# A change to a kernel

A Trainium2 kernel in raw Bass. Each change is traced through the code before it is run; then its result is given, and at the end why.

## The inputs

From the reference program:

~~~python
kernel_name = 'mk_seq_preln_d1_jaxref_r4_95ad8f'
~~~

The reference program's inputs, by name, type and shape:

~~~text
L0_attn_hidden_states: float32 [1, 2048, 512]
L0_attn_Wq: float32 [512, 512]
L0_attn_Wk: float32 [512, 512]
L0_attn_Wv: float32 [512, 512]
L0_attn_Wb: float32 [512, 8]
L0_attn_conv_q: float32 [512, 4]
L0_attn_conv_k: float32 [512, 4]
L0_attn_conv_v: float32 [512, 4]
L0_attn_norm_w: float32 [64]
L0_attn_Wo: float32 [512, 512]
L0_ffn_gate_w: float32 [16, 512]
L0_ffn_expert_up_w: float32 [16, 704, 512]
L0_ffn_expert_down_w: float32 [16, 512, 352]
L0_ffn_shared_up_w: float32 [1408, 512]
L0_ffn_shared_down_w: float32 [512, 704]
~~~

## The kernel

This version passes the check below. Parts that the changes do not touch are left out, as marked.

~~~python
from contextlib import ExitStack
import concourse.bass as bass
from concourse import mybir
F32 = mybir.dt.float32
I32 = mybir.dt.int32
ALU = mybir.AluOpType
ACT = mybir.ActivationFunctionType
AX = mybir.AxisListType
P = 128
T, D = 2048, 512
H, DH = 8, 64
NT = T // P
DC = D // P
HH = H // 2
TAPS = 4
HALO = TAPS - 1
LEVELS = 6
E = 16
LN_EPS, L2_EPS, RMS_EPS = 1e-5, 1e-6, 1e-5
T_STARTS = 4
T_UPDATES = 4 * (LEVELS - 1) + 2
def t_updates(k, hf):
    return 4 * (k - 1) + (2 * hf + 2 if k < LEVELS else hf + 1)
class Tile:
    def __init__(self, v, par):
        self.v, self.par = v, par
def wait_tile(eng, sem, tile, per_tile=1, k=None):
    k = per_tile if k is None else k
    eng.wait_ge(sem, tile.v * per_tile + k)
def wait_before(eng, sem, tile, per_tile=1, back=1):
    if isinstance(tile.v, int) and tile.v < back:
        return
    eng.wait_ge(sem, (tile.v - (back - 1)) * per_tile)
class Chain:
    def __init__(self, eng, sem, per_tile):
        self.eng, self.sem, self.n, self.k = eng, sem, per_tile, 0
    def begin(self, tile):
        assert self.k in (0, self.n), (self.k, self.n)
        self.tile, self.k = tile, 0
        self.started = not (isinstance(tile.v, int) and tile.v == 0)
    def done(self, ins):
        ins.then_inc(self.sem, 1)
        self.k += 1
        return self.k
    def wait(self, k=None):
        k = self.k if k is None else k
        if k or self.started:
            self.eng.wait_ge(self.sem, self.tile.v * self.n + k)
def run_tiles(eng, step):
    a, b = (lambda v: Tile(v, 0)), (lambda v: Tile(v, 1))
    step(None, a(0), None)
    step(a(0), b(1), None)
    step(b(1), a(2), a(0))
    with eng.Fori(2, NT - 2, 2) as i:
        step(a(i), b(i + 1), b(i - 1))
        step(b(i + 1), a(i + 2), a(i))
    step(a(NT - 2), b(NT - 1), b(NT - 3))
    step(b(NT - 1), None, a(NT - 2))
    step(None, None, b(NT - 1))
def attention(nc, es, x_d, wq_d, wk_d, wv_d, wb_d, cq_d, ck_d, cv_d, nw_d, wo_d, gw_d, xall, x2nT, lg, stat2, xs_d):
    def sb(name, shape, dt=F32):
        return es.enter_context(nc.sbuf_tensor(name, shape, dt))
    def sem(name):
        return es.enter_context(nc.semaphore(name))
    ident = sb("ident", [P, P])
    causal = sb("causal", [P, P])
    xor_i, xor_j = sb("xor_i", [P, P], I32), sb("xor_j", [P, P], I32)
    dist = sb("dist", [P, P])
    dist_lo, dist_up = sb("dist_lo", [P, P]), sb("dist_up", [P, P])
    ge_a, ge_b = sb("ge_a", [P, P]), sb("ge_b", [P, P])
    m_lo = sb("m_lo", [P, LEVELS, P], I32)
    m_up = sb("m_up", [P, LEVELS, P], I32)
    nhalf = sb("nhalf", [P, 16])
    w3 = sb("w3", [P, 3, DC, D])
    wb = sb("wb", [P, DC, H])
# ... lines 76 to 92 left out
    nkb = sb("nkb", [P, D])
    vb = [sb(f"vb{i}", [P, D]) for i in range(2)]
    QT, KT, KBT = ([sb(f"{n}{i}", [P, DC, P]) for i in range(2)] for n in ("QT", "KT", "KBT"))
    AT, Ti, TiT, Ys, PT = ([sb(f"{n}{i}", [P, HH, P]) for i in range(2)] for n in ("AT", "Ti", "TiT", "Ys", "PT"))
    S = sb("S", [P, HH * DH])
    R, U = sb("R", [P, 2, HH, DH]), sb("U", [P, 2, HH, DH])
    osb, osq, on = sb("osb", [P, D]), sb("osq", [P, D]), sb("on", [P, D])
    so, ro = sb("so", [P, H]), sb("ro", [P, H])
    oT = sb("oT", [P, DC, P])
    st2, mv2, r2, ve2 = sb("st2", [P, 6]), sb("mv2", [P, 2]), sb("r2", [P, 1]), sb("ve2", [P, 1])
    x2n = sb("x2n", [P, D])
    x2g = sb("x2g", [P, DC, P])
    zeros = sb("zeros", [P, D])
    def bank(name):
        return es.enter_context(nc.psum_tensor(name, [P, D], F32))
    pY, pZ, pZT = ([bank(f"{n}{i}") for i in range(2)] for n in ("pY", "pZ", "pZT"))
    pF = [bank(f"pF{i}") for i in range(2)]
    s_zero, s_zeroed, s_stat = sem("zeros_ready"), sem("slots_zeroed"), sem("stat2_kept")
    (s_xload, s_wload, s_wo, s_iota, s_const, s_masks, s_wos, s_S0,
     s_stats, s_r1, s_xn, s_xTp, s_xnT, s_proj, s_raw, s_conv, s_sil, s_bp, s_th, s_beta, s_nbeta,
     s_tokp, s_tok, s_sq, s_vb, s_ss, s_rqk, s_knorm, s_back, s_qkT,
     s_D1, s_AT, s_T0, s_PT, s_Y, s_Ys, s_Z, s_T, s_Rp, s_R, s_Up, s_U, s_Op, s_O, s_Sp, s_S,
     s_so, s_ro, s_on, s_oTp, s_oT, s_yp, s_x2, s_r2, s_x2n, s_x2Tp, s_x2nT, s_lgp, s_lg,
     c_dF, c_dD, c_dB, c_aF, c_init) = (sem(n) for n in (
# ... lines 117 to 124 left out
        "dve_front", "dve_delta", "dve_back", "act_front", "init_chain"))
    def heads(ap):
        return ap.rearrange("p (h d) -> p h d", d=DH)
    def mats(ap):
        return ap.rearrange("p (h n) -> p h n", n=P)
    def over_heads(ap):
        return ap.unsqueeze(2).to_broadcast([P, H, DH])
    def by_half(buf, hf):
        return buf[:, :].rearrange("p (n f d) -> p f n d", f=2, d=DH)[:, hf]
    def settle(eng):
        eng.nop(nofuse=True)
        eng.wait_ge(s_const, 5)
    def over_mats(ap):
        return ap.unsqueeze(1).to_broadcast([P, HH, P])
    with nc.Block() as block:
        @block.sync
        def _(sp):
            xv = x_d.rearrange("b (t p) d -> p (b t) d", p=P)
            for g in range(4):
                sp.dma_start(xall[:, 4 * g:4 * g + 4, :], xv[:, 4 * g:4 * g + 4, :]).then_inc(s_xload, 16)
                if g == 0:
                    for i, w in enumerate((wq_d, wk_d, wv_d)):
                        sp.dma_start(w3[:, i], w.rearrange("(c p) n -> p c n", p=P)).then_inc(s_wload, 16)
                    sp.dma_start(wb[:, :, :], wb_d.rearrange("(c p) n -> p c n", p=P)).then_inc(s_wload, 16)
                    for i, w in enumerate((cq_d, ck_d, cv_d)):
                        sp.dma_start(cw[:, DC * i:DC * i + DC, :], w.rearrange("(c p) n -> p c n", p=P))\
                          .then_inc(s_wload, 16)
            for i in range(2):
                sp.dma_start(nw[DH * i:DH * i + DH, :], nw_d.rearrange("(p o) -> p o", o=1)).then_inc(s_wo, 16)
            sp.dma_start(wo[:, :, :], wo_d.rearrange("(c p) n -> p c n", p=P)).then_inc(s_wo, 16)
            sp.dma_start(gw[:, :, :], gw_d.rearrange("(c p) n -> p c n", p=P)).then_inc(s_wo, 16)
            rows = xs_d.rearrange("(p r) d -> p r d", p=P)
            R4 = rows.shape[1] // 4
            sp.wait_ge(s_zero, 1)
            for i in range(4):
                sp.dma_start(rows[:, R4 * i:R4 * (i + 1), :], zeros[:, :].unsqueeze(1).to_broadcast([P, R4, D]))\
                  .then_inc(s_zeroed, 16)
            sp.wait_ge(s_zeroed, 16 * 4)
        @block.gpsimd
        def _(pool):
            pool.memset(ident[:, :], 0.0).then_inc(s_const, 1)
            pool.memset(causal[:, :], 1.0).then_inc(s_const, 1)
            pool.memset(nhalf[:, :], -0.5).then_inc(s_const, 1)
# ... lines 168 to 179 left out
            def rstd1(t):
                wait_tile(pool, s_stats, t)
                wait_before(pool, s_xn, t)
                pool.tensor_tensor(r1[:, :], ve1[:, :], nhalf[:, 0:1], ALU.pow).then_inc(s_r1, 1)
# ... lines 184 to 198 left out
            def o_rnorm(t):
                wait_tile(pool, s_so, t)
                wait_before(pool, s_on, t)
                pool.tensor_tensor(ro[:, :], so[:, :], nhalf[:, 0:H], ALU.pow).then_inc(s_ro, 1)
            def rstd2(t):
                wait_tile(pool, s_x2, t, 2)
                wait_before(pool, s_stat, t, 2)
                pool.tensor_tensor(r2[:, :], ve2[:, :], nhalf[:, 0:1], ALU.pow).then_inc(s_r2, 1)
            def step(t, nxt, prev):
                if nxt:
                    rstd1(nxt)
                if prev:
                    o_rnorm(prev)
                    rstd2(prev)
                if nxt:
                    qk_norms(nxt)
            run_tiles(pool, step)
        @block.scalar
        def _(act):
            cf = Chain(act, c_aF, 3)
            def xT_copy(t):
                wait_tile(act, s_xTp, t)
                wait_before(act, s_bp, t)
                act.activation(xnT[:, :, :], mats(pF[0][:, :]), ACT.Copy).then_inc(s_xnT, 1)
            def raw_copy(t, i):
                if i == 0:
# ... lines 225 to 244 left out
            def tok_copy(t, i):
                wait_tile(act, s_tokp, t, 3, i + 1)
                wait_before(act, s_knorm, t, 3)
                act.activation(tok[:, i, :], pF[(1, 0)[i]][:, :], ACT.Copy).then_inc(s_tok, 1)
                wait_before(act, s_ss, t, 2)
                act.activation(sq[:, i, :], pF[(1, 0)[i]][:, :], ACT.Square).then_inc(s_sq, 1)
            def back_copy(t, i):
                dst = (QT, KT, KBT)[i][t.par]
                wait_tile(act, s_back, t, 3, i + 1)
                wait_before(act, s_Op, t, back=2)
                act.activation(dst[:, :, :], mats(pF[i % 2][:, :]), ACT.Copy,
                               scale=DH ** -0.5 if i == 0 else 1.0).then_inc(s_qkT, 1)
            def at_copy(t, hf):
                wait_tile(act, s_D1, t, 2, hf + 1)
                wait_before(act, s_Z, t, 12)
                wait_before(act, s_T0, t, T_STARTS)
                act.activation(AT[hf][:, :, :], mats(pZ[hf][:, :]), ACT.Copy).then_inc(s_AT, 1)
            def y_copy(t, k, hf):
                wait_tile(act, s_Y, t, 2 * LEVELS, 2 * k - 1 + hf)
                if k > 1:
                    wait_tile(act, s_Z, t, 2 * LEVELS, 2 * k - 3 + hf)
                else:
                    wait_before(act, s_Z, t, 2 * LEVELS)
                if k < LEVELS:
                    act.activation(Ys[hf][:, :, :], mats(pY[hf][:, :]), ACT.Copy).then_inc(s_Ys, 1)
                else:
                    act.activation(Ys[hf][DH:P, :, 0:DH], mats(pY[hf][DH:P, :])[:, :, 0:DH], ACT.Copy)\
                       .then_inc(s_Ys, 1)
            def u_copy(t):
                wait_tile(act, s_Up, t)
                wait_before(act, s_Sp, t)
                act.activation(U[:, :, :, :], pZT[0][:, :].rearrange("p (f n d) -> p f n d", f=2, d=DH), ACT.Copy)\
                   .then_inc(s_U, 1)
# ... lines 278 to 284 left out
            def oT_copy(t):
                wait_tile(act, s_oTp, t)
                wait_before(act, s_yp, t)
                act.activation(oT[:, :, :], mats(pF[1][:, :]), ACT.Copy).then_inc(s_oT, 1)
            def x2T_copy(t):
                wait_tile(act, s_x2Tp, t)
                wait_before(act, s_lgp, t)
                act.activation(x2g[:, :, :], mats(pF[0][:, :]), ACT.Copy).then_inc(s_x2nT, 1)
                act.activation(x2nT[:, :, bass.ts(t.v, P)], mats(pF[0][:, :]), ACT.Copy).then_inc(s_x2nT, 1)
            def step(t, nxt, prev):
                if t:
                    at_copy(t, 0)
                    at_copy(t, 1)
                for k in range(1, LEVELS + 1):
                    if t:
                        y_copy(t, k, 0)
                        y_copy(t, k, 1)
                    if nxt:
                        if k == 1:
                            xT_copy(nxt)
                            raw_copy(nxt, 0)
                        elif k == 2:
                            raw_copy(nxt, 1)
                            raw_copy(nxt, 2)
                        elif k == 3:
                            tanh(nxt)
                            silu(nxt, 0)
                        elif k == 4:
                            silu(nxt, 1)
                            tok_copy(nxt, 0)
                        elif k == 5:
                            silu(nxt, 2)
                            tok_copy(nxt, 1)
                    if prev:
                        if k == 3:
                            oT_copy(prev)
                        elif k == 6:
                            x2T_copy(prev)
                if t:
                    u_copy(t)
                    o_copy(t)
                if nxt:
                    for i in range(3):
                        back_copy(nxt, i)
            run_tiles(act, step)
        @block.tensor
        def _(pe):
            def xT(t):
# ... lines 333 to 377 left out
            def gram(t, hf):
                if hf == 0:
                    wait_tile(pe, s_qkT, t, 3)
                    wait_before(pe, s_O, t, 4)
                    wait_before(pe, s_S, t)
                q, k, kb = QT[t.par], KT[t.par], KBT[t.par]
                for n in range(HH):
                    rows, cols = slice(DH * hf, DH * hf + DH), slice(n * P, (n + 1) * P)
                    pe.matmul(pZ[hf][:, cols], k[rows, n, :], kb[rows, n, :], start=True, stop=True)
                    pe.matmul(pY[hf][:, cols], kb[rows, n, :], k[rows, n, :], start=True, stop=True)
                    mm = pe.matmul(pZT[hf][:, cols], k[rows, n, :], q[rows, n, :], start=True, stop=True)
                mm.then_inc(s_D1, 1)
            def level_y(t, k, hf):
                if k == 1:
                    wait_tile(pe, s_AT, t, 2, hf + 1)
                    wait_tile(pe, s_T0, t, T_STARTS, 2 * hf + 2)
                else:
                    wait_tile(pe, s_Ys, t, 2 * LEVELS, 2 * k - 3 + hf)
                    wait_tile(pe, s_T, t, T_UPDATES, t_updates(k - 1, hf))
                if k == LEVELS:
                    settle(pe)
                for n in range(HH):
                    if k < LEVELS:
                        mm = pe.matmul(pY[hf][:, n * P:(n + 1) * P], AT[hf][:, n, :], Ti[hf][:, n, :],
                                       start=True, stop=True)
                    else:
                        mm = pe.matmul(pY[hf][DH:P, n * P:n * P + DH], AT[hf][0:DH, n, DH:P], Ti[hf][0:DH, n, 0:DH],
                                       start=True, stop=True)
                mm.then_inc(s_Y, 1)
            def level_z(t, k, hf):
                wait_tile(pe, s_Ys, t, 2 * LEVELS, 2 * k - 1 + hf)
                if k == 1:
                    wait_tile(pe, s_PT, t, 2, hf + 1)
                if k == LEVELS:
                    settle(pe)
                for n in range(HH):
                    cols = slice(n * P, (n + 1) * P)
                    if k < LEVELS:
                        pe.matmul(pZ[hf][:, cols], TiT[hf][:, n, :], Ys[hf][:, n, :], start=True, stop=True)
                        mm = pe.matmul(pZT[hf][:, cols], Ys[hf][:, n, :], TiT[hf][:, n, :], start=True, stop=True)
                    else:
                        mm = pe.matmul(pZT[hf][0:DH, n * P + DH:(n + 1) * P], Ys[hf][DH:P, n, 0:DH],
                                       TiT[hf][DH:P, n, DH:P], start=True, stop=True)
                mm.then_inc(s_Z, 1)
            def state_out(t):
                wait_tile(pe, s_Ys, t, 2 * LEVELS)
                if isinstance(t.v, int) and t.v == 0:
                    pe.wait_ge(s_S0, 1)
                else:
# ... lines 427 to 488 left out
                mm.then_inc(s_lgp, 1)
            pe.wait_ge(s_wload, 7 * 16)
            pe.wait_ge(s_const, 5)
            def step(t, nxt, prev):
                if t:
                    gram(t, 0)
                    gram(t, 1)
                for k in range(1, LEVELS + 1):
                    if t:
                        level_y(t, k, 0)
                        level_y(t, k, 1)
                        level_z(t, k, 0)
                    if k == 1 and nxt:
                        xT(nxt)
                    if k == 2 and nxt:
                        project(nxt, 1)
                    if k == 3 and nxt:
                        betas(nxt)
                    if k == 4:
                        if prev:
                            out_proj(prev, nxt)
                    if k == 5 and nxt:
                        to_tokens_k(nxt, prev)
                    if k == 6 and prev:
                        x2T(prev, nxt)
                    if t:
                        level_z(t, k, 1)
                    if k == 1 and nxt:
                        project(nxt, 0)
                    if k == 2 and nxt:
                        project(nxt, 2)
                    if k == 3 and prev:
                        oT_turn(prev, nxt)
                    if k == 4 and nxt:
                        to_tokens_q(nxt, prev)
                    if k == 5 and nxt:
                        to_tokens(nxt, 2)
                    if k == 6 and prev:
                        gate(prev, nxt)
                if t:
                    state_out(t)
                    solve(t)
                    outputs(t)
                if nxt:
                    for i in range(3):
                        if i == 0 and prev:
                            wait_tile(pe, s_x2nT, prev, 2)
                        if i == 1 and prev:
                            wait_tile(pe, s_lg, prev)
                        to_channels(nxt, i)
# ... lines 539 to 546 left out
            run_tiles(pe, step)
        @block.vector
        def _(dve):
            fr, de, ba = Chain(dve, c_dF, 2 + 6 * 6 + 2), Chain(dve, c_dD, 4), Chain(dve, c_dB, 3)
            dve.memset(S[:, :], 0.0).then_inc(s_S0, 1)
            dve.memset(raw[:, :, P:P + HALO], 0.0).then_inc(s_S0, 1)
            dve.memset(zeros[:, :], 0.0).then_inc(s_zero, 1)
            dve.wait_ge(s_iota, 2)
            dve.tensor_tensor(xor_j[:, :], xor_i[:, :], xor_j[:, :], ALU.bitwise_xor).then_inc(s_masks, 1)
            dve.wait_ge(s_masks, 1)
            dve.tensor_copy(dist[:, :], xor_j[:, :]).then_inc(s_masks, 1)
            dve.wait_ge(s_const, 7)
            n = 0
            for src, dst in ((dist_lo, m_lo), (dist_up, m_up)):
                for k in range(LEVELS):
                    if n:
                        dve.wait_ge(c_init, n)
                    dve.tensor_scalar(ge_a[:, :], src[:, :], float(2 ** k), None, ALU.is_ge).then_inc(c_init, 1)
                    dve.tensor_scalar(ge_b[:, :], src[:, :], float(2 ** (k + 1)), None, ALU.is_ge).then_inc(c_init, 1)
                    n += 2
                    dve.wait_ge(c_init, n)
                    dve.tensor_tensor(dst[:, k, :], ge_a[:, :], ge_b[:, :], ALU.subtract).then_inc(c_init, 1)
                    n += 1
            dve.wait_ge(c_init, n)
            dve.wait_ge(s_wload, 7 * 16)
            dve.wait_ge(s_wo, 4 * 16)
            for c in range(DC):
                dve.tensor_scalar(wo[:, c, :], wo[:, c, :], nw[:, 0:1], None, ALU.mult).then_inc(s_wos, 1)
            def ln1_stats(t):
                fr.begin(t)
                if isinstance(t.v, int) and t.v < 2:
                    dve.wait_ge(s_xload, 16 if t.v == 0 else 4 * 16)
                fr.wait(0)
                wait_before(dve, s_xn, t)
                settle(dve)
# ... lines 582 to 632 left out
            def start_t(t, hf):
                if hf == 0:
                    de.begin(t)
                wait_before(dve, s_Up, t)
                wait_before(dve, s_Op, t)
                if hf == 0:
                    wait_before(dve, s_T, t, T_UPDATES)
                a = de.done(dve.tensor_copy(Ti[hf][:, :, :], over_mats(ident[:, :])))
                b = de.done(dve.tensor_copy(TiT[hf][:, :, :], over_mats(ident[:, :])))
                wait_tile(dve, s_D1, t, 2, hf + 1)
                dve.tensor_tensor(PT[hf][:, :, :], mats(pZT[hf][:, :]), over_mats(causal[:, :]), ALU.mult)\
                   .then_inc(s_PT, 1)
                de.wait(b)
                settle(dve)
                dve.copy_predicated(Ti[hf][:, :, :], over_mats(m_lo[:, 0, :]), mats(pY[hf][:, :])).then_inc(s_T0, 1)
                wait_tile(dve, s_AT, t, 2, hf + 1)
                settle(dve)
                dve.copy_predicated(TiT[hf][:, :, :], over_mats(m_up[:, 0, :]), AT[hf][:, :, :]).then_inc(s_T0, 1)
            def update_t(t, k, hf):
                wait_tile(dve, s_Z, t, 2 * LEVELS, 2 * k - 1 + hf)
                if k == 1:
                    wait_tile(dve, s_T0, t, T_STARTS, 2 * hf + 2)
                else:
                    wait_tile(dve, s_T, t, T_UPDATES, t_updates(k - 1, hf))
                if k < LEVELS:
                    settle(dve)
                    dve.copy_predicated(Ti[hf][:, :, :], over_mats(m_lo[:, k, :]), mats(pZ[hf][:, :]))\
                       .then_inc(s_T, 1)
                    dve.copy_predicated(TiT[hf][:, :, :], over_mats(m_up[:, k, :]), mats(pZT[hf][:, :]))\
                       .then_inc(s_T, 1)
                else:
                    dve.tensor_copy(TiT[hf][0:DH, :, DH:P], mats(pZT[hf][0:DH, :])[:, :, DH:P]).then_inc(s_T, 1)
            def make_r(t):
                wait_tile(dve, s_vb, t)
                wait_before(dve, s_Up, t)
                for hf in range(2):
                    wait_tile(dve, s_Rp, t, 2, hf + 1)
                    dve.tensor_tensor(R[:, hf], heads(pY[hf][:, 0:HH * DH]), by_half(vb[t.par], hf), ALU.add)\
                       .then_inc(s_R, 1)
# ... lines 672 to 711 left out
            def step(t, nxt, prev):
                if nxt:
                    ln1_stats(nxt)
                if prev:
                    o_sums(prev)
                if t:
                    start_t(t, 0)
                    start_t(t, 1)
                if nxt:
                    make_xn(nxt)
                if prev:
                    make_on(prev)
                for k in range(1, LEVELS + 1):
                    for hf in range(2):
                        if t:
                            update_t(t, k, hf)
                        if nxt and 2 <= k <= 4:
                            conv(nxt, k - 2, hf)
                        if k == 3 and hf == 1 and nxt:
                            betas(nxt)
                        if k == 4 and hf == 1 and prev:
                            make_x2(prev)
                        if k == 5 and hf == 0:
                            if nxt:
                                sums(nxt, 0)
                        if k == 5 and hf == 1:
                            if nxt:
                                sums(nxt, 1)
                                make_vb(nxt)
                            if prev:
                                make_x2n(prev)
                        if k == 6 and hf == 1 and prev:
                            logits(prev)
                if t:
                    make_r(t)
                    update_s(t)
            run_tiles(dve, step)
I = 352
IC = [P, P, I - 2 * P]
G, TOPG, K = 4, 2, 4
NE = E + 2
NQ = 80
assert NQ == K * T // P + E
NS = 3
UPW = DC * 2 * I
DNW = len(IC) * D
def routing(nc, es, lg, wsel, pos, qslot, qexp, tiles_to):
    def sb(name, shape, dt=F32):
        return es.enter_context(nc.sbuf_tensor(name, shape, dt))
# ... lines 761 to 764 left out
    before, ones = sb("before", [P, P]), sb("ones", [P, P])
# ... lines 766 to 771 left out
    pre = es.enter_context(nc.psum_tensor("pre", [P, NT * E], F32))
    tot = es.enter_context(nc.psum_tensor("tot", [P, NT * E], F32))
    s_z, s_e, s_d, s_k, s_sel, s_cnt = (es.enter_context(nc.semaphore(n)) for n in (
# ... lines 775 to 779 left out
        def _(act):
            act.wait_ge(s_z, 1)
            act.activation(z[:, :, :], z[:, :, :], ACT.Exp).then_inc(s_e, 1)
        @block.gpsimd
        def _(pool):
            pool.memset(before[:, :], 1.0).then_inc(s_k, 1)
            pool.memset(ones[:, :], 1.0).then_inc(s_k, 1)
            pool.iota(qi[:, :], pattern=[[1, NQ]], base=0, channel_multiplier=0,
                      allow_small_or_imprecise_dtypes=True).then_inc(s_k, 1)
            pool.wait_ge(s_k, 3)
            pool.affine_select(out=before[:, :], in_=before[:, :], compare_op=ALU.is_gt, fill=0.0,
                               base=0, pattern=[[1, P]], channel_multiplier=-1).then_inc(s_k, 1)
        @block.tensor
        def _(pe):
            pe.wait_ge(s_k, 4)
            pe.wait_ge(s_sel, 1)
            flat = sel[:, :, :].rearrange("p t e -> p (t e)")
            pe.matmul(pre[:, :], before[:, :], flat, start=True, stop=True).then_inc(s_cnt, 1)
            pe.matmul(tot[:, :], ones[:, :], flat, start=True, stop=True).then_inc(s_cnt, 1)
# ... lines 799 to 877 left out
def experts(nc, es, wup_d, wdn_d, xs_d, ys_d, xall, x2nT, stat2, wsel, pos, qslot, qexp, tiles_to, out):
    N = 512
    NG = T // N
    TPG = N // P
    def sb(name, shape, dt=F32):
        return es.enter_context(nc.sbuf_tensor(name, shape, dt))
    def sem(name):
        return es.enter_context(nc.semaphore(name))
    w = sb("w", [P, NS, UPW + DNW])
    ident = sb("ident2", [P, P])
# ... lines 888 to 896 left out
    def bank(n):
        return es.enter_context(nc.psum_tensor(n, [P, N], F32))
# ... lines 899 to 911 left out
    UPS, DNS = NG * len(IC), NG * TPG
# ... lines 913 to 925 left out
    def first(q):
        return isinstance(q, int) and q == 0
# ... lines 928 to 936 left out
        def _(sp):
            xv = xs_d.rearrange("(q p) d -> q p d", p=P)
            yv = ys_d.rearrange("(q p) d -> q p d", p=P)
            sp.wait_ge(s_scat, 16 * NT * K)
            for q in range(2):
                sp.dma_start(xs[q][:, :], xv[q]).then_inc(s_xl[q], 16)
            def body(q, par):
                if not (isinstance(q, int) and q >= NQ - 2):
                    sp.wait_ge(s_xTp, q + 1)
                    sp.dma_start(xs[par][:, :], xv[q + 2]).then_inc(s_xl[par], 16)
                if not first(q):
                    sp.wait_ge(s_y, q)
                    sp.dma_start(yv[q - 1], y[1 - par][:, :]).then_inc(s_ys[1 - par], 16)
            run_slots(sp, body)
            ov = out.rearrange("b (t p) d -> p (b t) d", p=P)
            for i in range(NG):
                sp.wait_ge(s_comb, (i + 1) * TPG)
                sp.dma_start(ov[:, TPG * i:TPG * i + TPG, :], xall[:, TPG * i:TPG * i + TPG, :]).then_inc(s_out, 16)
            sp.wait_ge(s_out, 16 * NG)
        @block.gpsimd
        def _(pool):
            def load(s, expert):
                b = s % NS
                pool.dma_start(w[:, b, 0:UPW].rearrange("p (c n) -> p c n", c=DC),
                               wup_d[expert].rearrange("(c p) n -> p c n", p=P)).then_inc(s_w, 16)
                pool.dma_start(w[:, b, UPW:UPW + 2 * D].rearrange("p (c n) -> p c n", c=2),
                               wdn_d[expert, 0:2 * P, :].rearrange("(c p) n -> p c n", p=P)).then_inc(s_w, 16)
                pool.dma_start(w[0:IC[2], b, UPW + 2 * D:UPW + DNW], wdn_d[expert, 2 * P:I, :]).then_inc(s_w, 16)
            load(0, E)
            pool.memset(ident[:, :], 0.0).then_inc(s_id, 1)
            pool.wait_ge(s_id, 1)
            pool.affine_select(out=ident[:, :], in_=ident[:, :], compare_op=ALU.not_equal, fill=1.0,
                               base=0, pattern=[[-1, P]], channel_multiplier=1).then_inc(s_id, 1)
            for i in range(NT):
                pool.wait_ge(s_x2n, i + 1)
                for j in range(K):
                    pool.indirect_dma_start(out=xs_d[:, :], out_offset=bass.IndirectOffsetOnAxis(
                        ap=pos[:, i, j:j + 1], axis=0), in_=x2n[:, i, :], in_offset=None).then_inc(s_scat, 16)
                if i in (1, 3):
                    s = (i + 1) // 2
                    pool.wait_ge(s_w, 48 * s)
                    load(s, s - 1)
            for s in range(NS, NE):
                pool.wait_ge(s_w, 48 * s)
                if s == NS:
                    pool.wait_ge(s_sdn, DNS)
                else:
                    done = pool.value_load(tiles_to[0:1, s - NS - 1:s - NS], min_val=1, max_val=NQ)
                    pool.wait_ge(s_yp, done)
                    pool.nop(nofuse=True)
                    pool.wait_ge(s_id, 2)
                load(s, s - 1 if s <= E else E + 1)
            for par in range(2):
                pool.wait_ge(s_ys[par], 16 * NQ // 2)
            for i in range(NT):
                if i >= 2:
                    pool.wait_ge(s_comb, i - 1)
                for j in range(K):
                    pool.indirect_dma_start(out=gath[i % 2][:, j, :], out_offset=None, in_=ys_d[:, :],
                                            in_offset=bass.IndirectOffsetOnAxis(ap=pos[:, i, j:j + 1], axis=0))\
                        .then_inc(s_gath[i % 2], 16)
        @block.scalar
        def _(act):
            def shared(half):
                for u in range(UPS):
                    m = IC[u % 3]
                    n = UPS * half + u
                    wait_pos(act, s_sa, n - 1)
                    act.wait_ge(s_sup, n + 1)
                    act.activation(ssg[u % 2][0:m, :], pG[u % 2][0:m, :], ACT.Silu).then_inc(s_ssg, 1)
            def turned_rows(q, par):
                act.wait_ge(s_xTp, q + 1)
                wait_pos(act, s_up, q - 1)
                act.activation(xsT[par][:, :, :], pX[:, :].rearrange("p (c n) -> p c n", c=DC), ACT.Copy)\
                   .then_inc(s_xT, 1)
            def body(q, par):
                if first(q):
                    turned_rows(0, 0)
                if not first(q):
                    act.wait_ge(s_aTp, q)
                    wait_pos(act, s_yp, q - 1)
                    act.activation(aT[:, 0:2, :], pA[:, 0:2 * P].rearrange("p (c n) -> p c n", c=2), ACT.Copy)\
                       .then_inc(s_aT, 1)
                    act.activation(aT[0:IC[2], 2, :], pA[0:IC[2], 2 * P:3 * P], ACT.Copy).then_inc(s_aT, 1)
                if not last(q):
                    turned_rows(q + 1, 1 - par)
                if not end(q):
                    act.wait_ge(s_gp, q + 1)
                    wait_pos(act, s_a, q)
                    act.activation(g[:, :], pG[0][:, 0:I], ACT.Silu).then_inc(s_g, 1)
                if not first(q):
                    act.wait_ge(s_yp, q)
                    if not (isinstance(q, int) and q < 3):
                        act.wait_ge(s_ys[1 - par], (q - 1 - (1 - par)) * 8)
                    act.activation(y[1 - par][:, :], pYq[:, :], ACT.Copy).then_inc(s_y, 1)
            shared(0)
            run_slots(act, body)
            shared(1)
# ... lines 1035 to 1167 left out
def program(nc, x, wq, wk, wv, wb, cq, ck, cv, nw, wo, gw, wup, wdn, out):
    with ExitStack() as es:
        xall = es.enter_context(nc.sbuf_tensor("xall", [P, NT, D], F32))
        x2nT = es.enter_context(nc.sbuf_tensor("x2nT", [P, DC, T], F32))
        lg = es.enter_context(nc.sbuf_tensor("lg", [P, NT, E], F32))
        stat2 = es.enter_context(nc.sbuf_tensor("stat2", [P, NT, 2], F32))
        wsel = es.enter_context(nc.sbuf_tensor("wsel", [P, NT, K], F32))
        pos = es.enter_context(nc.sbuf_tensor("pos", [P, NT, K], I32))
        qslot = es.enter_context(nc.sbuf_tensor("qslot", [1, NQ], I32))
        qexp = es.enter_context(nc.sbuf_tensor("qexp", [1, NQ], I32))
        tiles_to = es.enter_context(nc.sbuf_tensor("tiles_to", [1, E], I32))
        xs_d = nc.dram_tensor("slot_rows", (NQ * P, D), F32, kind="Internal").ap()
        ys_d = nc.dram_tensor("slot_results", (NQ * P, D), F32, kind="Internal").ap()
# ... lines 1181 to 1186 left out
_INS = ['L0_attn_hidden_states', 'L0_attn_Wq', 'L0_attn_Wk', 'L0_attn_Wv', 'L0_attn_Wb', 'L0_attn_conv_q',
        'L0_attn_conv_k', 'L0_attn_conv_v', 'L0_attn_norm_w', 'L0_attn_Wo']
def kernel(**inputs):
# ... lines 1190 to 1201 left out
    for n, a in laid.items():
        a = np.ascontiguousarray(a)
        arrays[f"in_{n}"] = a
        args.append(nc.dram_tensor(f"in_{n}", a.shape, mybir.dt.from_np(a.dtype), kind="ExternalInput").ap())
    args.append(nc.dram_tensor("out_0", (1, T, D), F32, kind="ExternalOutput").ap())
# ... lines 1207 to 1210 left out
~~~

## The check

Each version is built for the chip and then run in the instruction-level simulator with its race detector on. The run must end, and the outputs must be finite and agree with the reference within bounds. A version can fail by a data race, a semaphore race, a deadlock, NaN or inf, wrong values, a read of memory that it has not written, or a refusal by the build. The simulator fills memory that was never written with NaN and refuses most reads of bytes that still belong to an earlier tile.

## Change 1, to the kernel above

~~~diff
--- before.py
+++ after.py
@@ -17,10 +17,16 @@
 LEVELS = 6
 E = 16
 LN_EPS, L2_EPS, RMS_EPS = 1e-5, 1e-6, 1e-5
+B = 32
+BLOCKS = P // B
 T_STARTS = 4
-T_UPDATES = 4 * (LEVELS - 1) + 2
-def t_updates(k, hf):
-    return 4 * (k - 1) + (2 * hf + 2 if k < LEVELS else hf + 1)
+T_SIGNALS = {1: 2, 2: 2, 3: 2, 4: 2, 5: 3, 6: 1}
+T_UPDATES = 2 * sum(T_SIGNALS.values())
+Y_SIGNALS = {1: 1, 2: 1, 3: 1, 4: 1, 5: 2, 6: 1}
+Y_COPIES = 2 * sum(Y_SIGNALS.values())
+def through(signals, k, hf, n=None):
+    n = signals[k] if n is None else n
+    return 2 * sum(signals[i] for i in range(1, k)) + signals[k] * hf + n
 class Tile:
     def __init__(self, v, par):
         self.v, self.par = v, par
@@ -65,11 +71,13 @@
     ident = sb("ident", [P, P])
     causal = sb("causal", [P, P])
     xor_i, xor_j = sb("xor_i", [P, P], I32), sb("xor_j", [P, P], I32)
-    dist = sb("dist", [P, P])
-    dist_lo, dist_up = sb("dist_lo", [P, P]), sb("dist_up", [P, P])
-    ge_a, ge_b = sb("ge_a", [P, P]), sb("ge_b", [P, P])
-    m_lo = sb("m_lo", [P, LEVELS, P], I32)
-    m_up = sb("m_up", [P, LEVELS, P], I32)
+    scratch = sb("scratch", [P, 5, P])
+    dist, dist_lo, dist_up, ge_a, ge_b = (scratch[:, i] for i in range(5))
+    zeros = scratch[:, 0:D // P].rearrange("p c n -> p (c n)")
+    dist_st = sb("dist_st", [P, B])
+    m_lo = sb("m_lo", [P, LEVELS - 1, B], I32)
+    m_up = sb("m_up", [P, LEVELS - 1, P], I32)
+    ident_st = sb("ident_st", [P, B])
     nhalf = sb("nhalf", [P, 16])
     w3 = sb("w3", [P, 3, DC, D])
     wb = sb("wb", [P, DC, H])
@@ -93,7 +101,13 @@
     nkb = sb("nkb", [P, D])
     vb = [sb(f"vb{i}", [P, D]) for i in range(2)]
     QT, KT, KBT = ([sb(f"{n}{i}", [P, DC, P]) for i in range(2)] for n in ("QT", "KT", "KBT"))
-    AT, Ti, TiT, Ys, PT = ([sb(f"{n}{i}", [P, HH, P]) for i in range(2)] for n in ("AT", "Ti", "TiT", "Ys", "PT"))
+    TiT, PT = ([sb(f"{n}{i}", [P, HH, P]) for i in range(2)] for n in ("TiT", "PT"))
+    AB, A5 = ([sb(f"{n}{i}", [P, HH, P]) for i in range(2)] for n in ("AB", "A5"))
+    A6 = [sb(f"A6_{i}", [DH, HH, DH]) for i in range(2)]
+    Tst, Yst, ZTs = ([sb(f"{n}{i}", [P, HH, B]) for i in range(2)] for n in ("Tst", "Yst", "ZTs"))
+    Y5 = [sb(f"Y5_{i}", [P, HH, P]) for i in range(2)]
+    Y6 = [sb(f"Y6_{i}", [P, HH, DH]) for i in range(2)]
+    T64 = [sb(f"T64_{i}", [DH, HH, DH]) for i in range(2)]
     S = sb("S", [P, HH * DH])
     R, U = sb("R", [P, 2, HH, DH]), sb("U", [P, 2, HH, DH])
     osb, osq, on = sb("osb", [P, D]), sb("osq", [P, D]), sb("on", [P, D])
@@ -102,11 +116,11 @@
     st2, mv2, r2, ve2 = sb("st2", [P, 6]), sb("mv2", [P, 2]), sb("r2", [P, 1]), sb("ve2", [P, 1])
     x2n = sb("x2n", [P, D])
     x2g = sb("x2g", [P, DC, P])
-    zeros = sb("zeros", [P, D])
     def bank(name):
         return es.enter_context(nc.psum_tensor(name, [P, D], F32))
     pY, pZ, pZT = ([bank(f"{n}{i}") for i in range(2)] for n in ("pY", "pZ", "pZT"))
     pF = [bank(f"pF{i}") for i in range(2)]
+    s_AB, s_st, s_T64, s_clear = sem("AB_ready"), sem("A_stack_psum"), sem("T64_ready"), sem("cleared")
     s_zero, s_zeroed, s_stat = sem("zeros_ready"), sem("slots_zeroed"), sem("stat2_kept")
     (s_xload, s_wload, s_wo, s_iota, s_const, s_masks, s_wos, s_S0,
      s_stats, s_r1, s_xn, s_xTp, s_xnT, s_proj, s_raw, s_conv, s_sil, s_bp, s_th, s_beta, s_nbeta,
@@ -127,6 +141,12 @@
         return ap.rearrange("p (h d) -> p h d", d=DH)
     def mats(ap):
         return ap.rearrange("p (h n) -> p h n", n=P)
+    def stack(ap):
+        return ap[:, 0:HH * B].rearrange("p (h n) -> p h n", n=B)
+    def over_blocks(ap):
+        return ap.unsqueeze(2).to_broadcast([P, HH, BLOCKS, B])
+    def blocks(ap):
+        return ap.rearrange("p h (b n) -> p h b n", n=B)
     def over_heads(ap):
         return ap.unsqueeze(2).to_broadcast([P, H, DH])
     def by_half(buf, hf):
@@ -136,6 +156,8 @@
         eng.wait_ge(s_const, 5)
     def over_mats(ap):
         return ap.unsqueeze(1).to_broadcast([P, HH, P])
+    def over_stack(ap):
+        return ap.unsqueeze(1).to_broadcast([P, HH, B])
     with nc.Block() as block:
         @block.sync
         def _(sp):
@@ -157,7 +179,7 @@
             R4 = rows.shape[1] // 4
             sp.wait_ge(s_zero, 1)
             for i in range(4):
-                sp.dma_start(rows[:, R4 * i:R4 * (i + 1), :], zeros[:, :].unsqueeze(1).to_broadcast([P, R4, D]))\
+                sp.dma_start(rows[:, R4 * i:R4 * (i + 1), :], zeros.unsqueeze(1).to_broadcast([P, R4, D]))\
                   .then_inc(s_zeroed, 16)
             sp.wait_ge(s_zeroed, 16 * 4)
         @block.gpsimd
@@ -204,11 +226,24 @@
                 wait_tile(pool, s_x2, t, 2)
                 wait_before(pool, s_stat, t, 2)
                 pool.tensor_tensor(r2[:, :], ve2[:, :], nhalf[:, 0:1], ALU.pow).then_inc(s_r2, 1)
+            def t64_blocks(t, hf):
+                wait_tile(pool, s_T, t, T_UPDATES, through(T_SIGNALS, 4, hf))
+                wait_before(pool, s_Z, t, 2 * LEVELS)
+                settle(pool)
+                for b in range(2):
+                    rows = slice(B * b, B * b + B)
+                    pool.tensor_copy(T64[hf][rows, :, B * b:B * b + B], Tst[hf][rows, :, :]).then_inc(s_T64, 1)
+            pool.wait_ge(s_clear, 2 * 4)
             def step(t, nxt, prev):
                 if nxt:
                     rstd1(nxt)
                 if prev:
                     o_rnorm(prev)
+                if t:
+                    t64_blocks(t, 0)
+                    t64_blocks(t, 1)
+                    wait_tile(pool, s_T64, t, 2 * 2)
+                if prev:
                     rstd2(prev)
                 if nxt:
                     qk_norms(nxt)
@@ -254,21 +289,33 @@
                 wait_before(act, s_Op, t, back=2)
                 act.activation(dst[:, :, :], mats(pF[i % 2][:, :]), ACT.Copy,
                                scale=DH ** -0.5 if i == 0 else 1.0).then_inc(s_qkT, 1)
-            def at_copy(t, hf):
+            def ab_copy(t, hf):
                 wait_tile(act, s_D1, t, 2, hf + 1)
-                wait_before(act, s_Z, t, 12)
+                wait_before(act, s_Z, t, 2 * LEVELS)
                 wait_before(act, s_T0, t, T_STARTS)
-                act.activation(AT[hf][:, :, :], mats(pZ[hf][:, :]), ACT.Copy).then_inc(s_AT, 1)
+                for b in range(BLOCKS):
+                    rows = slice(B * b, B * b + B)
+                    act.activation(AB[hf][rows, :, rows], mats(pZ[hf][rows, :])[:, :, rows], ACT.Copy).then_inc(s_AB, 1)
+            def a56_copy(t, hf):
+                wait_before(act, s_Z, t, 2 * LEVELS)
+                for b in (0, 2):
+                    rows, cols = slice(B * b, B * b + B), slice(B * b + B, B * b + 2 * B)
+                    act.activation(A5[hf][rows, :, cols], mats(pZ[hf][rows, :])[:, :, cols], ACT.Copy).then_inc(s_AT, 1)
+                act.activation(A6[hf][:, :, :], mats(pZ[hf][0:DH, :])[:, :, DH:P], ACT.Copy).then_inc(s_AT, 1)
             def y_copy(t, k, hf):
                 wait_tile(act, s_Y, t, 2 * LEVELS, 2 * k - 1 + hf)
                 if k > 1:
                     wait_tile(act, s_Z, t, 2 * LEVELS, 2 * k - 3 + hf)
                 else:
                     wait_before(act, s_Z, t, 2 * LEVELS)
-                if k < LEVELS:
-                    act.activation(Ys[hf][:, :, :], mats(pY[hf][:, :]), ACT.Copy).then_inc(s_Ys, 1)
+                if k < 5:
+                    act.activation(Yst[hf][:, :, :], stack(pY[hf][:, :]), ACT.Copy).then_inc(s_Ys, 1)
+                elif k == 5:
+                    for b in (1, 3):
+                        rows, cols = slice(B * b, B * b + B), slice(B * (b - 1), B * b)
+                        act.activation(Y5[hf][rows, :, cols], stack(pY[hf][rows, :]), ACT.Copy).then_inc(s_Ys, 1)
                 else:
-                    act.activation(Ys[hf][DH:P, :, 0:DH], mats(pY[hf][DH:P, :])[:, :, 0:DH], ACT.Copy)\
+                    act.activation(Y6[hf][DH:P, :, :], mats(pY[hf][DH:P, :])[:, :, 0:DH], ACT.Copy)\
                        .then_inc(s_Ys, 1)
             def u_copy(t):
                 wait_tile(act, s_Up, t)
@@ -293,12 +340,15 @@
                 act.activation(x2nT[:, :, bass.ts(t.v, P)], mats(pF[0][:, :]), ACT.Copy).then_inc(s_x2nT, 1)
             def step(t, nxt, prev):
                 if t:
-                    at_copy(t, 0)
-                    at_copy(t, 1)
+                    ab_copy(t, 0)
+                    ab_copy(t, 1)
                 for k in range(1, LEVELS + 1):
                     if t:
                         y_copy(t, k, 0)
                         y_copy(t, k, 1)
+                        if k == 1:
+                            a56_copy(t, 0)
+                            a56_copy(t, 1)
                     if nxt:
                         if k == 1:
                             xT_copy(nxt)
@@ -326,6 +376,7 @@
                 if nxt:
                     for i in range(3):
                         back_copy(nxt, i)
+            act.wait_ge(s_clear, 2 * 4)
             run_tiles(act, step)
         @block.tensor
         def _(pe):
@@ -384,43 +435,57 @@
                 for n in range(HH):
                     rows, cols = slice(DH * hf, DH * hf + DH), slice(n * P, (n + 1) * P)
                     pe.matmul(pZ[hf][:, cols], k[rows, n, :], kb[rows, n, :], start=True, stop=True)
-                    pe.matmul(pY[hf][:, cols], kb[rows, n, :], k[rows, n, :], start=True, stop=True)
                     mm = pe.matmul(pZT[hf][:, cols], k[rows, n, :], q[rows, n, :], start=True, stop=True)
                 mm.then_inc(s_D1, 1)
+            def stack_a(t, hf):
+                wait_tile(pe, s_AB, t, 2 * BLOCKS, BLOCKS * (hf + 1))
+                for n in range(HH):
+                    mm = pe.matmul(pY[hf][:, n * B:(n + 1) * B], AB[hf][:, n, :], ident_st[:, :], start=True, stop=True)
+                mm.then_inc(s_st, 1)
             def level_y(t, k, hf):
                 if k == 1:
-                    wait_tile(pe, s_AT, t, 2, hf + 1)
                     wait_tile(pe, s_T0, t, T_STARTS, 2 * hf + 2)
                 else:
-                    wait_tile(pe, s_Ys, t, 2 * LEVELS, 2 * k - 3 + hf)
-                    wait_tile(pe, s_T, t, T_UPDATES, t_updates(k - 1, hf))
+                    wait_tile(pe, s_Ys, t, Y_COPIES, through(Y_SIGNALS, k - 1, hf))
+                    wait_tile(pe, s_T, t, T_UPDATES, through(T_SIGNALS, k - 1, hf, 1))
+                if k == 5:
+                    wait_tile(pe, s_AT, t, 2 * 3, 3 * (hf + 1))
+                if k == LEVELS:
+                    wait_tile(pe, s_T64, t, 2 * 2, 2 * (hf + 1))
+                    settle(pe)
+                for n in range(HH):
+                    if k < LEVELS:
+                        mm = pe.matmul(pY[hf][:, n * B:(n + 1) * B], (AB if k < 5 else A5)[hf][:, n, :],
+                                       Tst[hf][:, n, :], start=True, stop=True)
+                    else:
+                        mm = pe.matmul(pY[hf][DH:P, n * P:n * P + DH], A6[hf][:, n, :], T64[hf][:, n, :],
+                                       start=True, stop=True)
+                mm.then_inc(s_Y, 1)
+            def level_z(t, k, hf):
+                wait_tile(pe, s_Ys, t, Y_COPIES, through(Y_SIGNALS, k, hf))
+                if k == 1:
+                    wait_tile(pe, s_PT, t, 2, hf + 1)
+                else:
+                    wait_tile(pe, s_T, t, T_UPDATES, through(T_SIGNALS, k - 1, hf))
                 if k == LEVELS:
                     settle(pe)
                 for n in range(HH):
-                    if k < LEVELS:
-                        mm = pe.matmul(pY[hf][:, n * P:(n + 1) * P], AT[hf][:, n, :], Ti[hf][:, n, :],
+                    if k < 5:
+                        mm = pe.matmul(pZT[hf][:, n * B:(n + 1) * B], TiT[hf][:, n, :], Yst[hf][:, n, :],
+                                       start=True, stop=True)
+                    elif k == 5:
+                        pe.matmul(pZ[hf][:, n * B:(n + 1) * B], TiT[hf][:, n, :], Y5[hf][:, n, 0:B],
+                                  start=True, stop=True)
+                        mm = pe.matmul(pZT[hf][:, n * 2 * B:(n + 1) * 2 * B].rearrange("p (g m) -> p g m", g=2),
+                                       Y5[hf][:, n, :],
+                                       TiT[hf][:, n, :].rearrange("p (g o m) -> p g o m", g=2, o=2)[:, :, 1],
                                        start=True, stop=True)
                     else:
-                        mm = pe.matmul(pY[hf][DH:P, n * P:n * P + DH], AT[hf][0:DH, n, DH:P], Ti[hf][0:DH, n, 0:DH],
-                                       start=True, stop=True)
-                mm.then_inc(s_Y, 1)
-            def level_z(t, k, hf):
-                wait_tile(pe, s_Ys, t, 2 * LEVELS, 2 * k - 1 + hf)
-                if k == 1:
-                    wait_tile(pe, s_PT, t, 2, hf + 1)
-                if k == LEVELS:
-                    settle(pe)
-                for n in range(HH):
-                    cols = slice(n * P, (n + 1) * P)
-                    if k < LEVELS:
-                        pe.matmul(pZ[hf][:, cols], TiT[hf][:, n, :], Ys[hf][:, n, :], start=True, stop=True)
-                        mm = pe.matmul(pZT[hf][:, cols], Ys[hf][:, n, :], TiT[hf][:, n, :], start=True, stop=True)
-                    else:
-                        mm = pe.matmul(pZT[hf][0:DH, n * P + DH:(n + 1) * P], Ys[hf][DH:P, n, 0:DH],
+                        mm = pe.matmul(pZT[hf][0:DH, n * P + DH:(n + 1) * P], Y6[hf][DH:P, n, :],
                                        TiT[hf][DH:P, n, DH:P], start=True, stop=True)
                 mm.then_inc(s_Z, 1)
             def state_out(t):
-                wait_tile(pe, s_Ys, t, 2 * LEVELS)
+                wait_tile(pe, s_Ys, t, Y_COPIES)
                 if isinstance(t.v, int) and t.v == 0:
                     pe.wait_ge(s_S0, 1)
                 else:
@@ -489,10 +554,13 @@
                 mm.then_inc(s_lgp, 1)
             pe.wait_ge(s_wload, 7 * 16)
             pe.wait_ge(s_const, 5)
+            pe.wait_ge(s_clear, 2 * 4)
             def step(t, nxt, prev):
                 if t:
                     gram(t, 0)
                     gram(t, 1)
+                    stack_a(t, 0)
+                    stack_a(t, 1)
                 for k in range(1, LEVELS + 1):
                     if t:
                         level_y(t, k, 0)
@@ -547,27 +615,36 @@
             run_tiles(pe, step)
         @block.vector
         def _(dve):
-            fr, de, ba = Chain(dve, c_dF, 2 + 6 * 6 + 2), Chain(dve, c_dD, 4), Chain(dve, c_dB, 3)
+            fr, de, ba = Chain(dve, c_dF, 2 + 6 * 6 + 2), Chain(dve, c_dD, 2 * 2 + 2 * 4), Chain(dve, c_dB, 3)
             dve.memset(S[:, :], 0.0).then_inc(s_S0, 1)
             dve.memset(raw[:, :, P:P + HALO], 0.0).then_inc(s_S0, 1)
-            dve.memset(zeros[:, :], 0.0).then_inc(s_zero, 1)
             dve.wait_ge(s_iota, 2)
             dve.tensor_tensor(xor_j[:, :], xor_i[:, :], xor_j[:, :], ALU.bitwise_xor).then_inc(s_masks, 1)
             dve.wait_ge(s_masks, 1)
             dve.tensor_copy(dist[:, :], xor_j[:, :]).then_inc(s_masks, 1)
             dve.wait_ge(s_const, 7)
             n = 0
-            for src, dst in ((dist_lo, m_lo), (dist_up, m_up)):
-                for k in range(LEVELS):
-                    if n:
-                        dve.wait_ge(c_init, n)
-                    dve.tensor_scalar(ge_a[:, :], src[:, :], float(2 ** k), None, ALU.is_ge).then_inc(c_init, 1)
-                    dve.tensor_scalar(ge_b[:, :], src[:, :], float(2 ** (k + 1)), None, ALU.is_ge).then_inc(c_init, 1)
+            for b in range(BLOCKS):
+                rows = slice(B * b, B * b + B)
+                dve.tensor_copy(dist_st[rows, :], dist_lo[rows, rows]).then_inc(c_init, 1)
+                dve.tensor_copy(ident_st[rows, :], ident[rows, rows]).then_inc(c_init, 1)
+                n += 2
+            for src, dst, width in ((dist_st, m_lo, B), (dist_up, m_up, P)):
+                for k in range(LEVELS - 1):
+                    dve.wait_ge(c_init, n)
+                    dve.tensor_scalar(ge_a[:, 0:width], src[:, :], float(2 ** k), None, ALU.is_ge).then_inc(c_init, 1)
+                    dve.tensor_scalar(ge_b[:, 0:width], src[:, :], float(2 ** (k + 1)), None, ALU.is_ge)\
+                       .then_inc(c_init, 1)
                     n += 2
                     dve.wait_ge(c_init, n)
-                    dve.tensor_tensor(dst[:, k, :], ge_a[:, :], ge_b[:, :], ALU.subtract).then_inc(c_init, 1)
+                    dve.tensor_tensor(dst[:, k, :], ge_a[:, 0:width], ge_b[:, 0:width], ALU.subtract)\
+                       .then_inc(c_init, 1)
                     n += 1
             dve.wait_ge(c_init, n)
+            dve.memset(zeros, 0.0).then_inc(s_zero, 1)
+            for buf in (AB, A5, Y5, T64):
+                for hf in range(2):
+                    dve.memset(buf[hf][:, :, :], 0.0).then_inc(s_clear, 1)
             dve.wait_ge(s_wload, 7 * 16)
             dve.wait_ge(s_wo, 4 * 16)
             for c in range(DC):
@@ -635,31 +712,45 @@
                     de.begin(t)
                 wait_before(dve, s_Up, t)
                 wait_before(dve, s_Op, t)
+                wait_before(dve, s_T64, t, 2 * 2)
                 if hf == 0:
                     wait_before(dve, s_T, t, T_UPDATES)
-                a = de.done(dve.tensor_copy(Ti[hf][:, :, :], over_mats(ident[:, :])))
-                b = de.done(dve.tensor_copy(TiT[hf][:, :, :], over_mats(ident[:, :])))
+                a = de.done(dve.tensor_copy(TiT[hf][:, :, :], over_mats(ident[:, :])))
+                b = de.done(dve.tensor_copy(Tst[hf][:, :, :], ident_st[:, :].unsqueeze(1).to_broadcast([P, HH, B])))
                 wait_tile(dve, s_D1, t, 2, hf + 1)
                 dve.tensor_tensor(PT[hf][:, :, :], mats(pZT[hf][:, :]), over_mats(causal[:, :]), ALU.mult)\
                    .then_inc(s_PT, 1)
                 de.wait(b)
+                wait_tile(dve, s_AB, t, 2 * BLOCKS, BLOCKS * (hf + 1))
                 settle(dve)
-                dve.copy_predicated(Ti[hf][:, :, :], over_mats(m_lo[:, 0, :]), mats(pY[hf][:, :])).then_inc(s_T0, 1)
-                wait_tile(dve, s_AT, t, 2, hf + 1)
+                dve.copy_predicated(TiT[hf][:, :, :], over_mats(m_up[:, 0, :]), AB[hf][:, :, :]).then_inc(s_T0, 1)
+                wait_tile(dve, s_st, t, 2, hf + 1)
                 settle(dve)
-                dve.copy_predicated(TiT[hf][:, :, :], over_mats(m_up[:, 0, :]), AT[hf][:, :, :]).then_inc(s_T0, 1)
+                dve.copy_predicated(Tst[hf][:, :, :], over_stack(m_lo[:, 0, :]), stack(pY[hf][:, :])).then_inc(s_T0, 1)
             def update_t(t, k, hf):
                 wait_tile(dve, s_Z, t, 2 * LEVELS, 2 * k - 1 + hf)
                 if k == 1:
                     wait_tile(dve, s_T0, t, T_STARTS, 2 * hf + 2)
                 else:
-                    wait_tile(dve, s_T, t, T_UPDATES, t_updates(k - 1, hf))
-                if k < LEVELS:
+                    wait_tile(dve, s_T, t, T_UPDATES, through(T_SIGNALS, k - 1, hf))
+                if k < 5:
                     settle(dve)
-                    dve.copy_predicated(Ti[hf][:, :, :], over_mats(m_lo[:, k, :]), mats(pZ[hf][:, :]))\
+                    dve.copy_predicated(Tst[hf][:, :, :], over_stack(m_lo[:, k, :]), stack(pZT[hf][:, :]))\
                        .then_inc(s_T, 1)
-                    dve.copy_predicated(TiT[hf][:, :, :], over_mats(m_up[:, k, :]), mats(pZT[hf][:, :]))\
-                       .then_inc(s_T, 1)
+                    a = de.done(dve.transpose(ZTs[hf][:, :, :].rearrange("p h n -> p (h n)"), pZT[hf][:, 0:HH * B]))
+                    de.wait(a)
+                    settle(dve)
+                    dve.copy_predicated(blocks(TiT[hf][:, :, :]),
+                                        blocks(m_up[:, k:k + 1, :]).to_broadcast([P, HH, BLOCKS, B]),
+                                        over_blocks(ZTs[hf][:, :, :])).then_inc(s_T, 1)
+                elif k == 5:
+                    wait_tile(dve, s_T64, t, 2 * 2, 2 * (hf + 1))
+                    dve.tensor_copy(T64[hf][B:2 * B, :, 0:B], stack(pZ[hf][B:2 * B, :])).then_inc(s_T, 1)
+                    for g in range(2):
+                        rows = slice(DH * g, DH * g + B)
+                        dve.tensor_copy(TiT[hf][rows, :, DH * g + B:DH * g + 2 * B],
+                                        pZT[hf][rows, 0:HH * 2 * B].rearrange("p (h g m) -> p h g m", g=2, m=B)[:, :, g])\
+                           .then_inc(s_T, 1)
                 else:
                     dve.tensor_copy(TiT[hf][0:DH, :, DH:P], mats(pZT[hf][0:DH, :])[:, :, DH:P]).then_inc(s_T, 1)
             def make_r(t):
~~~

### Trace

1. Hunks in order.
 - Constants: `B`, `BLOCKS`, `T_SIGNALS`, `Y_SIGNALS`, `through` replace `t_updates`.
 - SBUF: `scratch` holds the distance temporaries and `zeros`. `m_lo` becomes 5x32 and `m_up` 5x128. `AT`, `Ti`, `Ys` go; `AB`, `A5`, `A6`, `Tst`, `Yst`, `ZTs`, `Y5`, `Y6`, `T64`, `ident_st`, `dist_st` come.
 - Semaphores: `s_AB`, `s_st`, `s_T64`, `s_clear`.
 - Pool: `t64_blocks`. ACT: `ab_copy`, `a56_copy`, new `y_copy`.
 - PE: `gram` no longer writes pY; `stack_a` is new; `level_y` and `level_z` use stacked operands.
 - DVE: mask setup, clears, `start_t`, `update_t`, with chain `de` at 12.

2. Setup. Does `zeros` overwrite live temporaries? `dve.wait_ge(s_const, 7)` precedes the first use of `dist_lo`. Eight copies give c_init 8, and ten mask rounds add 30, so 38. `dve.wait_ge(c_init, n)` stands before `dve.memset(zeros, 0.0).then_inc(s_zero, 1)`, and SP waits on s_zero. The pool lines that fill `dist_lo` and `dist_up` are left out; the unchanged threshold of 7 is what DVE waits for. `ident_st` is filled before the same wait. Every partition slice starts at 0, 32, 64 or 96.

3. Clears. Four names times two halves is 8 increments, and ACT, PE and Pool each wait for `2 * 4` = 8. Is every zero region preserved? `AB` is later written only in diagonal blocks, `A5` in blocks (0,1) and (2,3), `Y5` in (1,0) and (3,2), and `T64` everywhere except rows 0:32, columns 32:64. That last block is the upper triangle of a lower-triangular T, so zero is right.

4. Start values. pZ = k.T @ kb is A transposed. `AB` takes its diagonal blocks, and `stack_a` computes AB.T @ ident_st, which is A's diagonal blocks stacked in 32 columns per head. `Tst` gets the lower mask 0 from pY, and `TiT` the upper mask 0 from AB. s_AB is 4 per half: waits for 4 and 8. s_st is 1 and 2. s_T0 is 2 and 4, and `level_y` waits `2 * hf + 2`. DVE's reads of pY are thus over before PE rewrites it. pY's older readers are covered by `wait_before(pe, s_O, t, 4)` in `gram`, and the R reads of `make_r` by the chain through U and O, whose PE lines are left out.

5. Levels 1 to 4. pY = blockdiag(A) @ Tst, so it is stacked. pZT = TiT.T @ Yst = T_b A_b T_b, also stacked. `Tst` takes it under `m_lo[:, k]`. The transpose of a [128,128] input gives independently transposed 32x32 blocks, as the Trainium skill's VectorE page states: row block b, head h becomes the transpose of Z_b for head h, exactly what `over_blocks(ZTs)` needs. Off-diagonal mask entries have distance at least 32, and masks 0 to 4 stop at 31, so the broadcast touches only diagonal blocks. The operands have three free dimensions at most and all start in quadrant 0.

6. Is the transpose ordered with its reader on the same engine? That page warns that same-engine read-after-write needs a semaphore. `de.wait(a)` is there. Count of `de`: start_t gives 2+2 and levels 1 to 4 give 8, total 12 = `2 * 2 + 2 * 4`. For tile 1 the first `de.wait(b)` asks 12+2. ZTs rewritten at level k+1 follows `through(T_SIGNALS, k, hf)`, whose second signal is the reader itself.

7. s_T numbers. Per tile 24. Level 1: 2, 4; level 4: 14, 16; level 5: 19, 22; level 6: 23, 24. `level_y(2,0)` waits for 1, so Tst is updated while pZT may still be in use by the transpose; it writes only pY. `level_z(2,0)` waits for 2 before writing pZT and reading TiT. `level_y(5,1)` waits 15, the Tst write of level 4, half 1. Does DVE overwrite Tst under PE? It waits s_Z of level k, later on PE than level_y(k).

8. s_Ys numbers. Total 14: levels 1 to 4 give 8, level 5 gives 10 and 12, level 6 gives 13 and 14. `state_out` waits `Y_COPIES` = 14. `y_copy` overwrites pY readers' buffers only after s_Z of the previous level.

9. Level 5. A5.T @ Tst puts A10 T0 in rows 32:64 and A32 T2 in rows 96:128. Y5 gets them in columns 0:32 and 64:96. pZ rows 32:64 = T1 A10 T0, copied into T64[32:64, :, 0:32]. pZT = Y5.T @ (TiT block columns 1 and 3), of 64 columns per head. Rows 0:32 with g=0 and rows 64:96 with g=1 are the transposed results, and go to TiT columns 32:64 and 96:128. Correct placement.
 pZ still holds the gram until then: `a56_copy` gives 3 signals per half, and `level_y` at k=5 waits 3 and 6 before PE writes pZ. Its D1 order is inherited from ACT's `ab_copy`.

10. Level 6. A6 is A transposed [0:64, 64:128], so A6.T @ T64 lands in pY[64:128]. `level_y(6)` waits s_T 17 or 20 (the T64 copy) and s_T64 2 or 4. Z is Y6.T @ TiT[64:128, 64:128], behind s_T 19 or 22. Both T64 reads of pZ are over before `state_out` or the next gram.

11. Can Pool's new wait deadlock? Pool waits s_T 14 and 16, both issued by DVE before `make_x2(prev)` and before `update_t(5,0)` waits s_T64. rstd2(prev) follows, needed by `make_x2n` at k=5, hf=1. Sums for `qk_norms(nxt)` come at k=5. `o_rnorm` and `rstd1` stay ahead of it. No cycle is printed; the body of qk_norms is left out.

12. Reuse across tiles. `start_t` waits s_T64 of the previous tile before Tst is rewritten, so Pool's read is done. Pool waits s_Z 12 per tile before rewriting T64. `ab_copy` waits previous s_Z and s_T0. A5 and A6 wait for s_Z too. The T64 block written by DVE follows the s_Z of level 5, later on PE than the last tile's read.

13. Space. New buffers add 21504 bytes and 12288 for removed AT, Ti, Ys leave +9216; masks and zeros give back about 4736. Net growth is about 4.4 KiB per partition. The full total cannot be formed, since many allocations are left out.

14. Weighing. No fault is met in the printed lines. The riskiest new access is the broadcast predicated copy from `ZTs` into `TiT`, closed by `de.wait(a)` and by the level_z wait `through(T_SIGNALS, k - 1, hf)`. What remains open is space and the hidden bodies. The forecast is a pass.

Verdict before the run: it passes the check (chance of passing: 82 in 100).

### Result

The version passed the check.

## Why change 1 passed

A near version failed with a data race:

~~~text
RaceCondition: Serialization hazard (Pool instruction with Q7 core 0 reading SBUF partitions 32-47 then Pool instruction with Q7 core 2 reading SBUF partitions 32-47): the earlier instruction is Pool instruction #34 and engine Pool is only synchronized with Pool instructions through #30 when the current instruction issues; two Q7 cores both reading, or both writing, the same 16 SBUF partitions at the same time can corrupt data and hang the Pool engine (seen on trn2 hardware). Make the Pool engine wait for the earlier instruction's completion before it issues the current one.
Earlier instruction:
[cut]
~~~

From that version to this one:

~~~diff
--- before.py
+++ after.py
@@ -230,4 +230,5 @@
                 wait_tile(pool, s_T, t, T_UPDATES, through(T_SIGNALS, 4, hf))
                 wait_before(pool, s_Z, t, 2 * LEVELS)
+                settle(pool)
                 for b in range(2):
                     rows = slice(B * b, B * b + B)
@@ -242,4 +243,5 @@
                     t64_blocks(t, 0)
                     t64_blocks(t, 1)
+                    wait_tile(pool, s_T64, t, 2 * 2)
                 if prev:
                     rstd2(prev)
~~~

The tightest place is on the Pool queue. `t64_blocks` copies `Tst[hf][rows, :, :]` with rows 0:32 and then 32:64. By the settled count from the operand's start partition, core 0 serves partitions 32 to 47 in the second copy. In an operand starting at 0, such as `r2[:, :]` of `rstd2`, core 2 serves them.

The rule comes from the message: two Q7 cores both reading, or both writing, the same 16 partitions must be separated by a completion wait. The GPSIMD page adds that consecutive Pool instructions are no barrier between cores.

`wait_tile(pool, s_T64, t, 2 * 2)` closes it. Each tile's four copies raise `s_T64` by four, so `rstd2` and `qk_norms` issue only after all have completed.

The near version lacked that wait. Its message has Pool synchronized through #30 and the earlier instruction #34, a gap that fits four copies. The pair is likely the last 32:64 copy and the first full-height operand after it. The message does not name the lines, and the body of `qk_norms` is left out. The added `settle(pool)` waits on `s_const`, which counts no copy; its effect alone is not run.

Data flow into `TiT` also holds, through `de.wait(a)` and the `s_T` waits.

On a chip. No chip run of this version is shown, and a pass in the simulator leaves that open.

The trace in hindsight. The forecast was right. Recounted: c_init 38, `de` 12, s_T 24, s_Ys 14, `s_T64` waits 2 and 4, net growth 4480 bytes. Steps 5 to 7 carry most of the verdict, with the transpose, its same-engine wait and the levels' signals.

The gap is in step 11. It asks of Pool only whether the new wait can deadlock, and never compares which Q7 core serves partitions 32 to 47 before and after the copies. The line that the near run shows to be needed is therefore never named, and step 14 ranks another access as riskiest.

Steps 2, 4 and 11 leaned on left-out lines, and step 13 could not form the total. The pass settles space and the absence of a deadlock in that build and run.

To carry over. When Pool gains compute instructions whose operands start at a partition other than 0, work out which Q7 core serves each 16 partitions there and in the neighbouring Pool instructions, and find a completion wait wherever the core differs.
